# A change to a kernel

A Trainium2 kernel in raw Bass. Each change is traced through the code before it is run; then its result is given, and at the end why.

## The inputs

The reference program's inputs, by name, type and shape:

~~~text
x: float32 [3125, 128]
src: int32 [100000]
dst: int32 [100000]
edge_weight: float32 [100000]
L0_gnn_W1: float32 [3, 128, 128]
L0_gnn_b1: float32 [3, 128]
L0_gnn_W2: float32 [3, 128, 128]
L0_gnn_b2: float32 [3, 128]
L0_gnn_gamma: float32 [3, 128]
L0_gnn_beta: float32 [3, 128]
L1_gnn_W_in: float32 [128, 32]
L1_gnn_b_in: float32 [32]
L1_gnn_Wl0: float32 [32, 128]
L1_gnn_bl0: float32 [128]
L1_gnn_Wr0: float32 [32, 128]
L1_gnn_br0: float32 [128]
L1_gnn_att0: float32 [4, 32]
L1_gnn_bo0: float32 [128]
L1_gnn_g0: float32 [128]
L1_gnn_be0: float32 [128]
L1_gnn_Wl1: float32 [128, 128]
L1_gnn_bl1: float32 [128]
L1_gnn_Wr1: float32 [128, 128]
L1_gnn_br1: float32 [128]
L1_gnn_att1: float32 [4, 32]
L1_gnn_bo1: float32 [128]
L1_gnn_g1: float32 [128]
L1_gnn_be1: float32 [128]
L1_gnn_Wl2: float32 [128, 128]
L1_gnn_bl2: float32 [128]
L1_gnn_Wr2: float32 [128, 128]
L1_gnn_br2: float32 [128]
L1_gnn_att2: float32 [4, 32]
L1_gnn_bo2: float32 [128]
L1_gnn_g2: float32 [128]
L1_gnn_be2: float32 [128]
L1_gnn_W_out: float32 [128, 128]
L1_gnn_b_out: float32 [128]
L2_gnn_hyperedge_weight: float32 [625]
L2_gnn_W: float32 [128, 128]
L2_gnn_b: float32 [128]
L3_gnn_mW1: float32 [257, 128]
L3_gnn_mb1: float32 [128]
L3_gnn_mW2: float32 [128, 128]
L3_gnn_mb2: float32 [128]
L3_gnn_uW1: float32 [256, 128]
L3_gnn_ub1: float32 [128]
L3_gnn_ln_g: float32 [128]
L3_gnn_ln_b: float32 [128]
L3_gnn_uW2: float32 [128, 128]
L3_gnn_ub2: float32 [128]
~~~

## The kernel

This version passes the check below. Parts that the changes do not touch are left out, as marked.

~~~python
from contextlib import ExitStack
from itertools import count
import concourse.bass as bass
from concourse import mybir
F32 = mybir.dt.float32
BF16 = mybir.dt.bfloat16
F16 = mybir.dt.float16
I32 = mybir.dt.int32
ALU = mybir.AluOpType
ACT = mybir.ActivationFunctionType
AX_X = mybir.AxisListType.X
N = 3125
E = 100000
D = 128
HYPER = 625
HEADS, HID = 4, 32
P = 125
WIN = N // P
TILES = E // P
RROWS = 100
TPR = TILES // RROWS
HALF = 4
QUADS = TILES // HALF
RING = 20
STAGES = RING // HALF
HELD = 18
TEAMS = QUADS + WIN - 1
BLOCKS = 14
BSTEPS = TEAMS // BLOCKS
BT = BSTEPS * HALF
SIDE_BLOCKS = BLOCKS // 2
GROUP = BSTEPS // 4
# ... lines 33 to 35 left out
STEPS = TEAMS * HALF
PAIR = 2 * HALF
LOOPS = TEAMS // 2
AHEAD = 4
PAD = STEPS + AHEAD * HALF
ACCW = D + 2 * HEADS + 1
ROW = D + HEADS
# ... lines 43 to 62 stand in the diff
FIELDS = 6
COLS = FIELDS * SIDE
UNIT = 16
FIVE = 5
assert QUADS % RING == 0 and RING % HALF == 0 and TILES % HALF == 0
# ... lines 68 to 72 left out
        self.eng, self.sem, self.n = eng, sem, 0
# ... lines 74 to 77 left out
def each(ap, n):
    return ap.unsqueeze(2).broadcast_to([ap.shape[0], ap.shape[1], n])
# ... lines 80 to 85 left out
class Scope:
# ... lines 87 to 92 left out
    def __exit__(self, *a):
        self.ctx.close()
        if self.used:
            rest = list(self.nc.free_semaphores)
            self.nc.clear_and_free_semaphores(self.used)
            freed = [n for n in self.nc.free_semaphores if n not in rest]
            self.nc.reset_free_semaphores(rest + freed)
    def sb(self, name, shape, dt=F32):
        return self.ctx.enter_context(self.nc.sbuf_tensor(f"{name}_{self.stage}", shape, dt))
    def ps(self, name, shape, dt=F32):
        return self.ctx.enter_context(self.nc.psum_tensor(f"{name}_{self.stage}", shape, dt))
    def sem(self, name):
        self.used.append(self.nc.alloc_semaphore(f"{name}_{self.stage}"))
        return self.used[-1]
# ... lines 107 to 110 left out
PIECES = ((0, 112), (112, P))
def wide(eng, dst, src, sem):
    for lo, hi in PIECES:
        eng.dma_start(dst[lo:hi], src[lo:hi]).then_inc(sem, 16)
def load(nc, pairs):
    with Scope(nc) as sc:
# ... lines 117 to 119 left out
        def _(sp):
            for dst, src in pairs:
                sp.dma_start(dst, src, allow_slow_non_contiguous=dst.shape[0] * dst.shape[-1] < 1000).then_inc(loaded, 16)
            sp.wait_ge(loaded, 16 * len(pairs))
def move_nodes(nc, dst, src):
    with Scope(nc) as sc:
# ... lines 126 to 128 left out
        def _(sp):
            wide(sp, dst, src, moved)
            sp.wait_ge(moved, 16 * len(PIECES))
def to_features(nc, ident, src, width, dst):
    with Scope(nc) as sc:
        bank = sc.ps("bank", [128, GROUPS, 512])
# ... lines 135 to 149 left out
        bank = sc.ps("bank", [128, GROUPS, 512])
# ... lines 151 to 166 left out
        bank = sc.ps("bank", [128, GROUPS, 512])
# ... lines 168 to 192 left out
        bank = sc.ps("bank", [128, GROUPS, 512])
# ... lines 194 to 205 left out
def normalize(nc, y, eps, before=None, gain=None, shift=None, func=None, after=None, store=None):
    with Scope(nc) as sc:
# ... lines 208 to 213 left out
        stored = sc.sem("stored")
# ... lines 215 to 259 left out
def normalize_to_features(nc, g, y, gain, shift, func, dst, onto=False):
    with Scope(nc) as sc:
# ... lines 262 to 266 left out
        bank = sc.ps("bank", [128, GROUPS, 512])
# ... lines 268 to 270 left out
        part = lambda q: slice(4 * q * P, 4 * q * P + span(q))
# ... lines 272 to 316 left out
        for sem in pair:
            eng.sem_inc(sem, 1)
def before(i, unit=1):
# ... lines 320 to 322 left out
def landed(i, dmas=1):
    return 16 * dmas * (i + 1)
def hold(eng, sem, value, held_up):
    eng.wait_ge(sem, value)
    eng.sem_inc(held_up, 1)
def gather_rows(pool, i, p, table, rows, raw, now, key, shift, held_up, freed, fetched, staged, rows_in):
    for sem in freed:
# ... lines 330 to 332 left out
    pool.tensor_scalar(now[:, p, :], raw[:, p, :], float(shift), 0.0, ALU.add, ALU.max).then_inc(staged[p], 1)
    hold(pool, staged[p], done(i), held_up)
    for j in range(HALF):
        pool.indirect_dma_start(rows[:, p, j, 0:D], None, table,
                                bass.IndirectOffsetOnAxis(ap=now[:, p, j:j + 1], axis=0)).then_inc(rows_in[p], 16)
# ... lines 338 to 345 left out
def add_sums(dve, g, i, p, sums, width, summed, added):
    w = window_of(dve, g, 2 * i + p)
    dve.wait_ge(summed[p], done(i))
    dve.wait_ge(added[1 - p], before(i + p))
    row = g.acc[:, bass.ds(w, 1), 0:width]
    dve.tensor_tensor(row, row, sums[:, p:p + 1, 0:width], ALU.add).then_inc(added[p], 1)
def sum_steps(pe, i, p, onehot, values, sums, width, made, values_ready, summed, added):
    pe.wait_ge(made[p], done(i))
    for sem, count in values_ready:
        pe.wait_ge(sem[p], count)
    pe.wait_ge(added[p], before(i))
    for j in range(HALF):
        ins = pe.matmul(sums[:, p, 0:width], onehot[:, p, j, :], values[:, p, j, 0:width], start=j == 0, stop=j == HALF - 1)
# ... lines 359 to 361 left out
def neighbour_sums(nc, g, table, y):
    width = D + 1
    with Scope(nc) as sc:
        rows = sc.sb("rows", [P, 2, HALF, width])
        now = sc.sb("now", [P, 2, HALF], I32)
        raw = sc.sb("raw", [P, 2, HALF])
        held_up = sc.sem("held_up")
# ... lines 369 to 371 left out
        fetched, staged, rows_in, made, summed, added = (sc.sems(x) for x in ("fetched", "staged", "rows_in", "made", "summed", "added"))
        block = sc.block()
        @block.sync
        def _(sp):
            with sp.If(many_pairs(sp, g)):
                sp.dma_start(by_window(table), y[:, :, :]).then_inc(tabled, 16)
# ... lines 378 to 387 left out
        def _(dve):
            with dve.If(many_pairs(dve, g)):
                prime(dve, made, added)
                dve.memset(rows[:, :, :, D:width], 1.0).then_inc(ones_set, 1)
# ... lines 392 to 400 left out
        def _(pe):
            with pe.If(many_pairs(pe, g)):
                prime(pe, summed)
                pe.wait_ge(ones_set, 1)
                with pe.Fori(0, LOOPS) as i:
                    for p in range(2):
                        sum_steps(pe, i, p, onehot, rows, sums, width, made, [(rows_in, landed(i, HALF))], summed, added)
def begin(eng, *sems):
    for sem in sems:
# ... lines 410 to 417 stand in the diff
                hold(pool, staged[n], landed(i), held_up)
            hold(pool, kept, RING * i + q + 1, held_up)
# ... lines 420 to 426 stand in the diff
        last = sp.value_load(g.quad_done[0:1, bass.ds(quad, 1)], min_val=1 + AHEAD, max_val=TEAMS + AHEAD)
        sp.wait_ge(step_done, last)
        sp.sem_inc(kept, 1)
    def quads(i):
# ... lines 431 to 441 stand in the diff
            if q % HALF == HALF - 1:
                stage(q // HALF, STAGES * i + STAGES + q // HALF)
    sp.sem_inc(kept, RING)
    for n in range(STAGES):
        stage(n, n)
    quads(0)
    with sp.Fori(1, QUADS // RING) as i:
        quads(i)
    for n in range(STAGES):
        sp.wait_ge(staged[n], landed(QUADS // RING))
# ... lines 452 to 467 left out
class Steps:
    def __init__(self, eng, sem, base=0):
        self.eng, self.sem, self.base, self.n = eng, sem, base, 0
    def run(self, ins):
        ins.then_inc(self.sem, 1)
        self.n += 1
    def join(self):
        self.eng.wait_ge(self.sem, self.base + self.n)
    def __call__(self, ins):
# ... lines 477 to 483 stand in the diff
        hot_t = sc.sb("hot_t", [P, AHEAD, HALF * P], BF16)
        parts = sc.sb("parts", [P, 3, WIN, ROW], BF16)
        z = sc.sb("z", [P, 2, HALF, D])
        flat = z[:, :, :, :].rearrange("p a j f -> p (a j f)")
        zs, rest = (flat[:, 0:FIVE * f].rearrange("p (w f) -> p w f", f=f) for f in (D, ROW))
        places = (BT * HEADS, 2 * HALF * HEADS, 2 * HALF * ACCW, ROW)
        ends_at = [sum(places[:n + 1]) for n in range(len(places))]
        assert ends_at[-1] <= 2 * PAD
        logit, bent, values, picked = (g.both.bitcast(F32)[:, e - n:e] for n, e in zip(places, ends_at))
        logit = logit.rearrange("p (s h) -> p s h", h=HEADS)
# ... lines 494 to 501 stand in the diff
        wide_tail = BT * (2 * HEADS + 1)
        assert wide_tail + 3 * HEADS * P <= WIN * ROW
# ... lines 504 to 507 left out
        run = sc.sb("run", [HEADS, 2, BT])
# ... lines 509 to 515 left out
        zp = sc.ps("zp", [P, 2, HALF, 256])
        sums = sc.ps("sums", [P, 2, 512])
# ... lines 518 to 527 stand in the diff
        names = ("made", "tailed", "weighted", "closed", "accd", "turned", "ends_ready", "ends_turned", "carry_ready", "carry_turned", "shifted", "exped", "weights_turned", "faded")
        made, tailed, weighted, closed, accd, turned, ends_ready, ends_turned, carry_ready, carry_turned, shifted, exped, weights_turned, faded = (sc.sem(x) for x in names)
        rows_in = [sc.sem(f"rows_in{q}") for q in range(RING)]
        staged = [sc.sem(f"staged{n}") for n in range(STAGES)]
        hot_t_in, hot_in = ([sc.sem(f"{x}{q}") for q in range(AHEAD)] for x in ("hot_t_in", "hot_in"))
# ... lines 533 to 549 stand in the diff
            act.copy(warmed[:, :], g.eps[0:P, :]).then_inc(warm, 1)
            def load_spread(k, q):
# ... lines 552 to 556 left out
            def widen(c, m, i, q):
                act.wait_ge(hot_in[q], landed(m))
                act.wait_ge(closed, after(c, 2))
# ... lines 560 to 570 stand in the diff
                    act.wait_ge(stored, landed(t - 1, len(PIECES)))
                act.copy(picked, bank).then_inc(evicted, 1)
# ... lines 573 to 635 stand in the diff
                for q in range(AHEAD):
                    c = last + AHEAD * i + q
                    widen(c, last // AHEAD + i, i, q)
                    load_hot(c + 2, (q + 2) % AHEAD)
            for q in range(AHEAD):
                widen(TEAMS - AHEAD + q, TEAMS // AHEAD - 1, GROUP - 1, q)
                if q < 2:
                    load_hot(TEAMS - AHEAD + q + 2, q + 2)
# ... lines 644 to 650 stand in the diff
            pe.sem_inc(mixed, len(CUTS))
            def spread_rows(k, m, q, source):
# ... lines 653 to 655 left out
                pe.wait_ge(hot_t_in[q], landed(m))
# ... lines 657 to 665 left out
            def sum_rows(c, q):
# ... lines 667 to 669 left out
                pe.wait_ge(weighted, after(c))
# ... lines 671 to 674 left out
            def pick(t, r, bank=mixture):
                pe.wait_ge(noded, len(CUTS) * t + r + 1)
# ... lines 677 to 684 stand in the diff
                if late_pick is not None:
                    hold(pe, noded, len(CUTS) * (late_pick + 1), held_up_too)
                hold(pe, summed, after(BSTEPS * b + BSTEPS - 1), held_up_too)
                for h in range(HEADS):
                    ins = pe.transpose(turn[0:BT, 0, h * P:(h + 1) * P], logit[:, :, h], g.ident[0:P, 0:P])
                ins.then_inc(turned, 1)
                if late_pick is not None:
                    hold(pe, accd, after(BSTEPS * b - 1), held_up_too)
                    pick(late_pick, 0, late)
                hold(pe, ends_ready, b + 1, held_up_too)
                for k in range(2):
                    ins = pe.transpose(turn[0:HEADS, 1, k * BT:(k + 1) * BT], ends[:, k, :], g.ident[0:BT, 0:BT])
                ins.then_inc(ends_turned, 1)
                hold(pe, carry_ready, b + 1, held_up_too)
                for k in range(2):
                    ins = pe.transpose(turn[0:BT, 1, 2 * BT + k * HEADS:2 * BT + (k + 1) * HEADS], carry_t[:, k, :], g.ident[0:HEADS, 0:HEADS])
                ins.then_inc(carry_turned, 1)
                if late_pick is not None:
                    for r in range(1, len(CUTS)):
                        pick(late_pick, r, late)
                places = step_places(nc, pe, g, BSTEPS * b + BSTEPS + 1) if more else None
                hold(pe, exped, b + 1, held_up_too)
                for n, t in enumerate((weight, mx)):
                    for h in range(HEADS):
                        pe.transpose(turn[0:P, n, h * BT:(h + 1) * BT], t[:, h, :], g.ident[0:BT, 0:BT])
                pe.matmul(sums[:, 0, 256:256 + HEADS], slot[:, :], delta[:, :], start=True, stop=True).then_inc(weights_turned, 1)
                if late_pick is not None:
                    hold(pe, evicted, late_pick + 1, held_up_too)
                return places
            def four_steps(b, i, places=None, picking=True):
                for q in range(AHEAD):
                    k = BSTEPS * b + AHEAD * i + q
                    if q or not (isinstance(i, int) and i == 0):
                        sum_rows(k - BSTEPS - 1, (q - 1) % AHEAD)
# ... lines 719 to 746 stand in the diff
                    places = softmax(b - 1, picked_by=PICKS - 1, late_pick=PICKS - 1)
                else:
                    places = softmax(b - 1, picked_by=PICKS)
                four_steps(b, 0, places, False)
# ... lines 751 to 753 left out
            softmax(BLOCKS - 1, more=False)
            with pe.Fori(0, GROUP) as i:
                for q in range(AHEAD):
                    sum_rows(TEAMS - BSTEPS + AHEAD * i + q, q)
# ... lines 758 to 775 stand in the diff
                    link(dve.tensor_copy(parts[:, part, w:w + FIVE, :], left))
                    if part < 2:
                        link(dve.tensor_tensor(rest[:, :, :], left, parts[:, part, w:w + FIVE, :], ALU.subtract))
                    left = rest[:, :, :]
            dve.sem_inc(own_ready, 1)
            for w in range(0, WIN, FIVE):
                five = slice(w, w + FIVE)
                link(dve.tensor_tensor(zs, xl[:, five, 0:D], xr[:, five, 0:D], ALU.add))
# ... lines 784 to 789 stand in the diff
            def logits(k, i, q):
                p, s = q % 2, bass.ds(HALF * AHEAD * i + HALF * q, HALF)
# ... lines 792 to 797 left out
                dve.tensor_reduce(bent[:, p, :, :], z[:, p, :, :].rearrange("p j (h c) -> p j h c", h=HEADS), AX_X, ALU.add).then_inc(reduced, 1)
                yield
# ... lines 800 to 807 stand in the diff
                                  rows[:, bass.ds(at, 1), :, 0:D].rearrange("p a j (h c) -> p (a j) h c", h=HEADS),
                                  tail[:, bass.ds(HALF * AHEAD * i + HALF * q, HALF), 0:HEADS].unsqueeze(3).broadcast_to([P, HALF, HEADS, HID]), ALU.mult).then_inc(weighted, 1)
# ... lines 810 to 814 left out
            def softmax(b):
# ... lines 816 to 828 left out
                dve.sem_inc(ends_ready, 1)
# ... lines 830 to 839 left out
                dve.sem_inc(carry_ready, 1)
# ... lines 841 to 851 left out
                dve.sem_inc(shifted, 1)
                first = g.first[:, bass.ds(BT * b, BT)]
                dve.wait_ge(weights_turned, b + 1)
                s.run(dve.tensor_copy(tail[:, :, 0:HEADS], turn[0:P, 0, 0:HEADS * BT].rearrange("p (h s) -> p s h", h=HEADS)))
                s.run(dve.tensor_tensor(tail[:, :, HEADS:2 * HEADS], turn[0:P, 1, 0:HEADS * BT].rearrange("p (h s) -> p s h", h=HEADS), each(first, HEADS), ALU.mult))
                s.run(dve.tensor_copy(tail[:, :, 2 * HEADS:2 * HEADS + 1], first.unsqueeze(2)))
                w = window_of(dve, g, BSTEPS * b)
                dve.wait_ge(faded, b + 1)
                acc = g.acc[:, bass.ds(w, 1), :].rearrange("p w f -> p (w f)")
                body = acc[:, 0:D].rearrange("p (h c) -> p h c", h=HEADS)
                s.run(dve.tensor_tensor(body, body, fade[:, :].unsqueeze(2).broadcast_to([P, HEADS, HID]), ALU.mult))
# ... lines 863 to 868 stand in the diff
                    if picking:
# ... lines 870 to 878 stand in the diff
                first = isinstance(i, int) and i == 0
                for q in range(AHEAD):
                    k = BSTEPS * b + AHEAD * i + q
                    c = k - BSTEPS
                    if picking:
                        choose(b, i, q)
                    for stage, _ in enumerate(logits(k, i, q)):
                        if stage == 0:
                            if q == 0:
                                pairs = step_pairs(nc, dve, g, c)
                            weigh(c, i, q, pairs[q][0])
# ... lines 890 to 907 stand in the diff
                rest_of(b, False)
            last = TEAMS - BSTEPS
            def close(i):
                pairs = step_pairs(nc, dve, g, last + AHEAD * i)
# ... lines 912 to 922 left out
def message_sums(nc, g, table, at, pa, pb):
# ... lines 924 to 927 left out
    with Scope(nc) as sc:
        rows = sc.sb("rows", [P, RING, HALF, D])
        now = sc.sb("now", [P, STAGES, HALF * HALF], I32)
# ... lines 931 to 936 left out
        nodes = sc.sb("nodes", [P, WIN])
        srcs = sc.sb("srcs", [P, SET * P], F16)
        hot_n = at.bitcast(BF16)[0:P, 0:WIN * P].rearrange("p (w e) -> p w e", e=P)
# ... lines 940 to 950 left out
        kept, here = sc.sem("kept"), sc.sem("here")
        names = ("held_up", "step", "own_ready", "rows_ready", "made", "spread", "added", "active", "summed", "accd")
        held_up, step, own_ready, rows_ready, made, spread, added, active, summed, accd = (sc.sem(x) for x in names)
        srcs_in, laid, noded, mixed, evicted, fetching = (sc.sem(x) for x in ("srcs_in", "laid", "noded", "mixed", "evicted", "fetching"))
        stored = sc.sems("stored")
        fetched = [sc.sem(f"fetched{n}") for n in range(len(OFTEN))]
        rows_in = [sc.sem(f"rows_in{q}") for q in range(RING)]
        staged = [sc.sem(f"staged{n}") for n in range(STAGES)]
        hot_in, hot_t_in, ew_in = ([sc.sem(f"{x}{q}") for q in range(AHEAD)] for x in ("hot_in", "hot_t_in", "ew_in"))
        block = sc.block()
# ... lines 961 to 974 stand in the diff
            prime(act, stored)
# ... lines 976 to 982 left out
            def widen(k, m, q):
                act.wait_ge(hot_in[q], landed(m))
# ... lines 985 to 988 left out
            def apply(k, p):
                act.wait_ge(added, after(k))
                act.wait_ge(summed, after(k, 2))
                act.activation(values[:, p, :, 0:D], z[:, p, :, :], ACT.Silu).then_inc(active, 1)
            flat_srcs = g.more_src.rearrange("t e -> (t e)")
            def load_srcs(s):
                act.dma_start(srcs[:, :], flat_srcs[bass.ds(SET * P * s, SET * P)].partition_broadcast(P)).then_inc(srcs_in, 16)
            def lay(s):
                act.wait_ge(srcs_in, landed(s))
                if not (isinstance(s, int) and s == 0):
                    act.wait_ge(noded, 2 * SET * s)
                act.copy(spread_srcs[:, 0:SET * P], srcs[:, :]).then_inc(laid, 1)
            def load_next(s):
                act.wait_ge(laid, s)
                load_srcs(s)
            def store_picked(t, p):
                act.wait_ge(evicted, t + 1 + 2)
                wide(act, g.more_rows[bass.ds(t, 1), :, :].rearrange("a p f -> (a p) f"), picked[:, p, :], stored[p])
            def four_quads(k):
                return step_quads(nc, act, g, k)[0]
            def batch(b, storing=True, laying=True, loading=True, late=None, last=False):
                for i in range(2):
                    first = steps * b + AHEAD * i
                    if not (last and i == 1):
                        quads = four_quads(first + AHEAD - 1)
# ... lines 1014 to 1033 left out
            quads = four_quads(0)
# ... lines 1035 to 1053 left out
        def _(pe):
# ... lines 1055 to 1066 left out
            def pick(t, p, r):
                lo, hi = halves[r]
                pe.wait_ge(noded, 2 * t + r + 1)
                if r == 0:
                    pe.wait_ge(evicted, t + 1)
                for w in range(lo, hi):
                    ins = pe.matmul(mixture[:, p, 0:3 * D], hot_n[:, w, :], row_parts[:, w, :, :].rearrange("p k f -> p (k f)"), start=w == 0, stop=w == WIN - 1)
                ins.then_inc(mixed, 1)
# ... lines 1075 to 1106 left out
        def _(dve):
# ... lines 1108 to 1112 left out
            for w in range(0, WIN, FIVE):
                rest = pa[:, w:w + FIVE, :]
                for k in range(3):
# ... lines 1116 to 1118 left out
                    rest = left[0:P, :, :]
            dve.sem_inc(rows_ready, 1)
            def point(t, j, r):
                lo, hi = halves[r]
                dve.wait_ge(mixed, 2 * t + r + 1)
                src = spread_srcs[:, j * P:(j + 1) * P].unsqueeze(1).broadcast_to([P, hi - lo, P])
                dve.tensor_tensor(hot_n[:, lo:hi, :], src, each(nodes[:, lo:hi], P), ALU.is_equal).then_inc(noded, 1)
# ... lines 1126 to 1190 left out
def take_sums(dve, bank, chunks, plus, out, taken=None):
# ... lines 1192 to 1199 left out
def scatter_to_sources(nc, g, table, y, out, plus, first=None):
    wide = N + 1
    chunks = [(k, min(512, N - 512 * k)) for k in range((N + 511) // 512)]
    with Scope(nc) as sc:
        rows = sc.sb("rows", [P, 2, HALF, D])
        now = sc.sb("now", [P, 2, HALF], I32)
        raw = sc.sb("raw", [P, 2, HALF])
        held_up = sc.sem("held_up")
        parts = [sc.sb(f"part{k}", [P, 2, HALF, D], BF16) for k in range(3)]
        nodes = sc.sb("nodes", [P, wide], F16)
        hot = sc.sb("hot", [P, 2, wide], BF16)
        zero = sc.sb("zero", [P, 512], BF16)
        bank = sc.ps("bank", [128, len(chunks), 512])
        cleared, finished, noded = sc.sem("cleared"), sc.sem("finished"), sc.sem("noded")
# ... lines 1214 to 1216 left out
        fetched, staged, rows_in, hot_made, hot_used = (sc.sems(x) for x in ("fetched", "staged", "rows_in", "hot_made", "hot_used"))
        cut = [sc.sems(f"cut{k}") for k in range(3)]
# ... lines 1219 to 1295 left out
        nodes = sc.sb("nodes", [P, SIDE], F16)
# ... lines 1297 to 1303 left out
        bank = sc.ps("bank", [128, 2, 512])
        back = sc.ps("back", [P, AHEAD, 8, D], BF16)
        names = ("noded", "drawn", "cleared", "hot_made", "loaded", "hot_t_made", "turned", "placed", "held_up", "held_up_too")
        noded, drawn, cleared, hot_made, loaded, hot_t_made, turned, placed, held_up, held_up_too = (sc.sem(x) for x in names)
# ... lines 1308 to 1311 left out
        kept = lambda i: before(i, 16 * len(PIECES))
# ... lines 1313 to 1455 left out
def sums_from_counts(nc, g, pairs, counts, weight, x, out, plus):
    low = HYPER // P
    chunks = [(k, min(512, N - 512 * k)) for k in range((N + 511) // 512)]
    RISE, KEEP, KINDS = 6, 6, 5
# ... lines 1460 to 1465 left out
        rest = sc.sb("rest", [P, FIVE, D])
# ... lines 1467 to 1473 left out
        bank = sc.ps("bank", [128, len(chunks), 512])
# ... lines 1475 to 1478 left out
        step, cleared, hw_in, hw_cut, cut, owned, biased, finished, used, flagged, totalled = (sc.sem(k) for k in names)
        raised, digit, lower = ([sc.sem(f"{k}{f}") for f in range(FIELDS)] for k in ("raised", "digit", "lower"))
        stored = [sc.sem(f"stored{r}") for r in range(KEEP)]
# ... lines 1482 to 1583 left out
def cut_rows(dve, link, y, rest, parts, cut, count=WIN):
    for w in range(0, count, FIVE):
        rows, left = y[:, w:w + FIVE, :], rest[:, w:w + FIVE, :]
# ... lines 1587 to 1592 left out
def sums_to_sources(nc, g, table, pairs, y, out, plus=None, count=WIN, meanwhile=None):
    chunks = [(k, min(512, N - 512 * k)) for k in range((N + 511) // 512)]
    with Scope(nc) as sc:
        rest = sc.sb("rest", [P, WIN, D])
# ... lines 1597 to 1599 left out
        bank = sc.ps("bank", [128, len(chunks), 512])
        step, cleared, cut, finished = (sc.sem(x) for x in ("step", "cleared", "cut", "finished"))
# ... lines 1602 to 1636 left out
def sums_to_hyperedges(nc, g, table, pairs, y):
    low = HYPER // P
    with Scope(nc) as sc:
        rest = sc.sb("rest", [P, WIN, D])
# ... lines 1641 to 1645 left out
        turn = sc.ps("turn", [P, FIVE, 8, D], BF16)
        sums = sc.ps("sums", [P, 2, 512])
        step, cleared, cut, finished, counts_in = (sc.sem(x) for x in ("step", "cleared", "cut", "finished", "counts_in"))
# ... lines 1649 to 1701 left out
def prepare(nc, g, sc, src, dst, edge_weight, x, nodes):
# ... lines 1703 to 1712 left out
    g.both = sc.sb("both", [P, 2 * PAD], I32)
# ... lines 1714 to 1725 left out
    g.picked_src = nc.dram_tensor("picked_src", (PICKS + PER, P), F16, kind="Internal").ap()
    g.more_src = nc.dram_tensor("more_src", (MORE, P), F16, kind="Internal").ap()
# ... lines 1728 to 1730 left out
    with Scope(nc) as s1:
        rlen = E // RROWS
        LATER = WIN - 1
# ... lines 1734 to 1748 left out
        part = s1.sb("part", [LATER, 1])
# ... lines 1750 to 1753 left out
        pick = s1.sb("pick", [RROWS, TPR, STEPS], BF16)
# ... lines 1755 to 1766 left out
        src16 = s1.sb("src16", [RROWS, 2, P], F16)
        with Scope(nc) as s2:
# ... lines 1769 to 1771 left out
            sourced, src_cut, dst_parted, src_parted, ew_cut, ew_left, natural, tiled, picks, picked, kept, x_in, slotted, rows_turned, rows_kept, tabled, halved = (s2.sem(k) for k in names)
            bank = s2.ps("bank", [P, 8, 512])
# ... lines 1774 to 1779 left out
            def _(sp):
                sp.dma_start(dst_i[:, :], dst.rearrange("(r l) -> r l", l=rlen)).then_inc(dst_in, 16)
                sp.dma_start(pre_i[1:RROWS, :], dst[rlen - 1:E - 1].rearrange("(r l) -> r l", l=rlen)).then_inc(pre_in, 16)
                sp.dma_start(pre_i[0:1, 1:rlen], dst[0:rlen - 1].rearrange("(r l) -> r l", r=1)).then_inc(pre_in, 16)
                sp.dma_start(src_i[:, :], src.rearrange("(r l) -> r l", l=rlen)).then_inc(src_in, 16)
# ... lines 1785 to 1791 stand in the diff
                sp.dma_start(g.tile_src, tile_src[:, :]).then_inc(kept, 16)
# ... lines 1793 to 1799 stand in the diff
                pool.memset(pre_i[0:1, 0:1], -1).then_inc(pre_set, 1)
                pool.memset(g.ident[:, :], 0.0).then_inc(zeroed, 1)
# ... lines 1802 to 1809 left out
            def _(act):
                act.wait_ge(sourced, 1)
                act.copy(src_parts[0][:, :], src_row[:, :]).then_inc(src_cut, 1)
                act.wait_ge(ew_in, 16)
                act.copy(ew_parts[0][:, :], ew_row[:, :]).then_inc(ew_cut, 1)
                for k in range(1, 3):
                    act.wait_ge(ew_left, k)
                    act.copy(ew_parts[k][:, :], ew_rest[k - 1][:, :]).then_inc(ew_cut, 1)
                for m in range(0, FIFTEEN, 4):
                    n = min(4, FIFTEEN - m)
                    act.wait_ge(rows_turned, m // 8 + 1)
                    act.copy(slot_rows[:, m:m + n, :], bank[0:SIXTY, m // 4 % 2, 0:n * P].rearrange("p (m l) -> p m l", l=P)).then_inc(rows_kept, 1)
# ... lines 1822 to 1825 left out
            def _(dve):
# ... lines 1827 to 1842 left out
                last = dst_row[:, rlen - 1:rlen]
# ... lines 1844 to 1846 left out
                dve.sem_inc(bordered, 1)
                dve.wait_ge(src_in, 16)
                link(dve.tensor_copy(src_row[:, :], src_i[:, :]))
                dve.sem_inc(sourced, 1)
                link(dve.tensor_scalar(src16[:, :, :], src_row[:, :].rearrange("r (h e) -> r h e", h=2)[:, :, rlen // 2 - P:rlen // 2], float(-(N // 2)), None, ALU.add))
                dve.sem_inc(halved, 1)
                link(dve.tensor_copy(dst_parts[0][:, :], dst_row[:, :]))
                link(dve.tensor_tensor(dst_parts[1][:, :], dst_row[:, :], dst_parts[0][:, :], ALU.subtract))
                dve.sem_inc(dst_parted, 1)
# ... lines 1856 to 1865 left out
                dve.sem_inc(compared, 1)
# ... lines 1867 to 1869 left out
                dve.sem_inc(src_parted, 1)
# ... lines 1871 to 1921 left out
                lo, key, field = g.src_lo[:, 0:STEPS], g.src_key[:, 0:STEPS], got[:, :]
# ... lines 1923 to 1986 left out
        bank = s1.ps("bank", [128, 8, 512])
        step, turned, taken, cols_ready, cols_turned, kept = (s1.sem(x) for x in ("step", "turned", "taken", "cols_ready", "cols_turned", "kept"))
# ... lines 1989 to 2036 left out
def by_window(table):
    return table.rearrange("(w p) f -> p w f", p=P)
# ... lines 2039 to 2042 left out
        ft = sc.sb("ft", [128, N])
# ... lines 2044 to 2092 left out
        mixed = sc.sb("mixed", [D, D])
        bank = sc.ps("bank", [128, 8, 512])
# ... lines 2095 to 2146 left out
        ft = sc.sb("ft", [128, N])
        xr = sc.sb("xr", [P, WIN, ROW])
# ... lines 2149 to 2153 left out
        late = sc.sb("late", [P, D])
# ... lines 2155 to 2240 left out
        ft = sc.sb("ft", [128, N])
        w = sc.sb("w", [128, D])
        wt = sc.sb("wt", [128, D])
        last = sc.sb("last", [P, P])
# ... lines 2245 to 2255 left out
        scatter_to_sources(nc, g, table, he, ft, None, first=(g.weight[:, :], g.beyond[:, :]))
        with Scope(nc) as s1:
            root = s1.sb("root", [P, WIN])
            turn = s1.ps("turn", [128, 512])
# ... lines 2260 to 2306 left out
        sums_to_sources(nc, g, table, pairs, he, ft, count=low, meanwhile=far_edges)
# ... lines 2308 to 2340 left out
            bank = s1.ps("bank", [128, GROUPS, 512])
# ... lines 2342 to 2361 left out
            bank = s1.ps("bank", [128, GROUPS, 512])
# ... lines 2363 to 2385 left out
        bank = sc.ps("bank", [128, 8, 512])
        summed, taken, stored, moved, step, joined, spread, ready = (sc.sem(x) for x in ("summed", "taken", "stored", "moved", "step", "joined", "spread", "ready"))
# ... lines 2388 to 2428 left out
def program(nc, a, out, upto=4):
    table = nc.dram_tensor("node_table", (N, D), F32, kind="Internal").ap()
    rows = nc.dram_tensor("row_table", (N, ROW), F32, kind="Internal").ap()
# ... lines 2432 to 2469 left out
~~~

## The check

Each version is built for the chip and then run in the instruction-level simulator with its race detector on. The run must end, and the outputs must be finite and agree with the reference within bounds. A version can fail by a data race, a semaphore race, a deadlock, NaN or inf, wrong values, a read of memory that it has not written, or a refusal by the build. The simulator fills memory that was never written with NaN and refuses most reads of bytes that still belong to an earlier tile. The race detector takes semaphore waits and drains, with what follows from them, as order. Queue order serves between TensorE's matmuls and transposes, except in the row-tile case below; on another engine it does not order a compute instruction's write after an earlier compute instruction's read, whatever the distance. It also counts as data races, when nothing orders them, two engines on one PSUM bank and 32-partition quadrant, reads included; two matmuls from different row tiles of one tiling mode into one bank and quadrant; and two Pool instructions in which different Q7 cores both read or both write the same 16 partitions, the cores being counted from each operand's start partition. A wait on an engine's compute instruction covers its earlier compute instructions. Most reads of SBUF or PSUM bytes last written under another tensor's name are refused, padding included.

## Change 1, to the kernel above

~~~diff
--- before.py
+++ after.py
@@ -43,20 +43,18 @@
 BIG = 1.0e30
 ROUND = 12582912.0
 EPS = 1e-5
-PICK = 4
-PER = 4
-FIRST = 2
-PICKS = QUADS // PICK
-PICKED = tuple(range(PICK - 1, RING, PICK))
+PICKED = tuple(q for q in range(2, RING, 2) if q % 10)
+PER = 6
+PICKS = len(PICKED) * (QUADS // RING - 1)
 EVERY = 2
 MORE = QUADS // EVERY
 OFTEN = tuple(range(EVERY - 1, RING, EVERY))
 SET = AHEAD
 SETS = MORE // SET
-CUTS = ((0, 9), (9, 17), (17, WIN))
-LAST = (PICKS - FIRST) // PER
-IDLE = GROUP - PER
-assert RING % PICK == 0 and FIRST <= GROUP and IDLE in (0, 1) and E // RROWS == 2 * HALF * P and FIRST + PER * LAST == PICKS and LAST < BLOCKS - 1
+CUTS = ((0, 13), (13, WIN))
+LAST = PICKS // PER
+SLOTS = AHEAD - 1
+assert E // RROWS == 2 * HALF * P and PER * LAST == PICKS and LAST < BLOCKS - 1 and GROUP * SLOTS == 2 * PER and GROUP == AHEAD
 GROUPS = (WIN + 3) // 4
 CHUNK = 261
 SIDE = 2 * CHUNK
@@ -410,8 +408,8 @@
         eng.sem_inc(sem, AHEAD)
 def after(k, lag=0):
     return k - lag + 1 + AHEAD
-def gather_quads(pool, table, rows, now, held_up, staged, kept, rows_in, picks=()):
-    with pool.Fori(0, QUADS // RING) as i:
+def gather_quads(pool, table, rows, now, held_up, staged, kept, rows_in, picks, since):
+    def quads(i, picks):
         for q in range(RING):
             n, lane = q // HALF, HALF * (q % HALF)
             if q % HALF == 0:
@@ -420,7 +418,11 @@
             for j in range(HALF - 1 if q in picks else HALF):
                 pool.indirect_dma_start(rows[:, q, j, :], None, table,
                                         bass.IndirectOffsetOnAxis(ap=now[:, n, lane + j:lane + j + 1], axis=0)).then_inc(rows_in[q], 16)
-def pass_quads(sp, g, now, staged, rows_in, here, kept, step_done, held, picks, lead, fetch, fetched, fetching):
+    for i in range(since):
+        quads(i, ())
+    with pool.Fori(since, QUADS // RING) as i:
+        quads(i, picks)
+def pass_quads(sp, g, now, staged, rows_in, here, kept, step_done, held, picks, since, lead, fetch, fetched, fetching):
     def stage(n, group):
         sp.dma_start(now[:, n, :], g.tile_src[:, bass.ds(HALF * HALF * group, HALF * HALF)]).then_inc(staged[n], 16)
     def free(quad):
@@ -431,11 +433,12 @@
         for q in range(RING):
             if q >= held or not isinstance(i, int):
                 free(RING * i + q - held)
-            if q + lead in picks:
+            picking = not isinstance(i, int) or i >= since
+            if picking and q + lead in picks:
                 fetch(i, q + lead)
-            if q in picks:
-                hold(sp, rows_in[q], landed(i, HALF - 1), fetching)
-                sp.wait_ge(fetched[picks.index(q)], landed(i, len(PIECES)))
+            if picking and q in picks:
+                hold(sp, rows_in[q], landed(i, HALF - 1) + 16 * since, fetching)
+                sp.wait_ge(fetched[picks.index(q)], landed(i - since, len(PIECES)))
             else:
                 sp.wait_ge(rows_in[q], landed(i, HALF))
             sp.sem_inc(here, 1)
@@ -477,7 +480,7 @@
         self.run(ins)
         self.join()
 def attention(nc, g, table, xl, xr, ft, att, own_att, own_logit):
-    SOFT = 37
+    SOFT = 38
     with Scope(nc) as sc:
         rows = sc.sb("rows", [P, RING, HALF, ROW])
         now = sc.sb("now", [P, STAGES, HALF * HALF], I32)
@@ -494,8 +497,10 @@
         bent = bent.rearrange("p (a j h) -> p a j h", a=2, h=HEADS)
         values = values.rearrange("p (a j f) -> p a j f", a=2, f=ACCW)
         nodes = sc.sb("nodes", [P, WIN])
-        srcs = sc.sb("srcs", [P, GROUP * P], F16)
-        hot_n = ft[0:P, :].rearrange("p (w e) -> p w e", e=P)
+        hot_n = ft.bitcast(BF16)[0:P, 0:N].rearrange("p (w e) -> p w e", e=P)
+        srcs = ft.bitcast(F16)[0:P, 2 * N - PER * P:2 * N].rearrange("p (t e) -> p t e", e=P)
+        top = sc.sb("top", [P, WIN, ROW], BF16)
+        lower = xr.bitcast(BF16).rearrange("p w (k f) -> p w k f", f=ROW)
         hot = sc.sb("hot", [P, AHEAD, HALF * P], BF16)
         hot32 = sc.sb("hot32", [P, 2, HALF * P])
         spare = xl[:, :, :].rearrange("p w f -> p (w f)")
@@ -518,10 +523,10 @@
         turn = sc.ps("turn", [128, 2, 512])
         mixture = turn[0:P, 1, 0:ROW]
         late = sums[:, 1, 256:256 + ROW]
-        wide_srcs = turn[0:P, 0, 0:GROUP * P]
+        spread_nodes = turn[0:P, 0, 0:WIN]
         held_up_too = sc.sem("held_up_too")
-        srcs_in, laid, noded, mixed, evicted, stored, fetching, returned = (sc.sem(x) for x in ("srcs_in", "laid", "noded", "mixed", "evicted", "stored", "fetching", "returned"))
-        fetched = [sc.sem(f"fetched{n}") for n in range(RING // PICK)]
+        srcs_in, noded, mixed, evicted, stored, fetching, returned, cut = (sc.sem(x) for x in ("srcs_in", "noded", "mixed", "evicted", "stored", "fetching", "returned", "cut"))
+        fetched = [sc.sem(f"fetched{n}") for n in range(len(PICKED))]
         store = g.picked_rows
         names = ("held_up", "warm", "own_ready", "step", "soft", "here", "kept", "spread", "reduced", "scaled", "summed")
         held_up, warm, own_ready, step, soft, here, kept, spread, reduced, scaled, summed = (sc.sem(x) for x in names)
@@ -533,17 +538,20 @@
         block = sc.block()
         @block.gpsimd
         def _(pool):
-            gather_quads(pool, table, rows, now, held_up, staged, kept, rows_in, PICKED)
+            gather_quads(pool, table, rows, now, held_up, staged, kept, rows_in, PICKED, 1)
         @block.sync
         def _(sp):
             def fetch(i, q):
-                t = RING // PICK * i + q // PICK
+                n = PICKED.index(q)
+                t = len(PICKED) * (i - 1) + n
                 hold(sp, stored, landed(t, len(PIECES)), fetching)
-                wide(sp, rows[:, q, HALF - 1, :], store[bass.ds(t, 1), :, :].rearrange("a p f -> (a p) f"), fetched[q // PICK])
-            pass_quads(sp, g, now, staged, rows_in, here, kept, weighted, HELD, PICKED, 2, fetch, fetched, fetching)
+                wide(sp, rows[:, q, HALF - 1, :], store[bass.ds(t, 1), :, :].rearrange("a p f -> (a p) f"), fetched[n])
+            pass_quads(sp, g, now, staged, rows_in, here, kept, weighted, HELD, PICKED, 1, 2, fetch, fetched, fetching)
             sp.wait_ge(mixed, len(CUTS) * (PICKS + 1))
+            sp.wait_ge(srcs_in, landed(LAST))
             sp.dma_start(ft[:, :], g.features).then_inc(returned, 16)
-            sp.wait_ge(returned, 16)
+            wide(sp, xr[:, :, :], by_window(table), returned)
+            sp.wait_ge(returned, 16 * (1 + len(PIECES)))
         @block.scalar
         def _(act):
             begin(act, made, tailed)
@@ -560,11 +568,8 @@
                 act.copy(hot32[:, q % 2, :], hot[:, q, :]).then_inc(made, 1)
                 act.copy(values[:, q % 2, :, D:ACCW], tail[:, bass.ds(HALF * AHEAD * i + HALF * q, HALF), :]).then_inc(tailed, 1)
             flat_srcs = g.picked_src.rearrange("t e -> (t e)")
-            def load_srcs(t, n=PER):
-                act.dma_start(srcs[:, 0:n * P], flat_srcs[bass.ds(t * P, n * P)].partition_broadcast(P)).then_inc(srcs_in, 16)
-            def lay(m, n=PER):
-                act.wait_ge(srcs_in, landed(m))
-                act.copy(wide_srcs[:, 0:n * P], srcs[:, 0:n * P]).then_inc(laid, 1)
+            def load_srcs(b):
+                act.dma_start(srcs, flat_srcs[bass.ds(PER * P * b, PER * P)].partition_broadcast(P)).then_inc(srcs_in, 16)
             def store_picked(t, bank=mixture):
                 act.wait_ge(mixed, len(CUTS) * (t + 2))
                 if not (isinstance(t, int) and t == 0):
@@ -573,63 +578,45 @@
                 act.wait_ge(evicted, t + 1)
                 wide(act, store[bass.ds(t, 1), :, :].rearrange("a p f -> (a p) f"), picked, stored)
             def weigh(b, picking):
+                if picking:
+                    act.wait_ge(noded, len(CUTS) * PER * (b + 1))
+                    load_srcs(b + 1)
                 act.wait_ge(shifted, b + 1)
                 act.activation(weight[:, :, :], weight[:, :, :], ACT.Exp).then_inc(exped, 1)
                 if picking:
-                    store_picked(PER * b + PER - 1 + FIRST, late)
+                    store_picked(PER * b + PER - 1, late)
                 act.wait_ge(weights_turned, b + 1)
                 act.activation(fade[:, :], sums[:, 0, 256:256 + HEADS], ACT.Exp).then_inc(faded, 1)
                 act.wait_ge(soft, SOFT * b + SOFT)
-            load_srcs(0, FIRST)
+            def store_done(b, i, q):
+                last = SLOTS * i + q - 1
+                if q and last % 2 and last < 2 * (PER - 1):
+                    store_picked(PER * b + last // 2)
+            load_srcs(0)
             for q in range(2):
                 load_spread(q, q)
-            lay(0, FIRST)
-            act.wait_ge(laid, 1)
-            load_srcs(FIRST)
-            for t in range(FIRST):
-                store_picked(t)
-            lay(1)
-            act.wait_ge(laid, 2)
-            load_srcs(PER + FIRST)
-            def spreads(i):
+            for i in range(GROUP):
                 for q in range(AHEAD):
                     load_spread(AHEAD * i + q + 2, (q + 2) % AHEAD)
-            spreads(0)
-            if IDLE == 0:
-                store_picked(FIRST)
-            with act.Fori(1, GROUP - 1) as i:
-                spreads(i)
-                store_picked(i - IDLE + FIRST)
-            spreads(GROUP - 1)
+                    store_done(0, i, q)
             for q in range(2):
                 load_hot(q, q)
             weigh(0, True)
-            def group(b, i):
+            def group(b, i, picking):
                 for q in range(AHEAD):
                     k, c = BSTEPS * b + AHEAD * i + q, BSTEPS * b + AHEAD * i + q - BSTEPS
                     widen(c, GROUP * b + i - GROUP, i, q)
                     load_spread(k + 2, (q + 2) % AHEAD)
                     load_hot(c + 2, (q + 2) % AHEAD)
-            def lay_next(b):
-                lay(b + 1)
-                act.wait_ge(laid, b + 2)
-                load_srcs(PER * b + PER + FIRST)
+                    if picking:
+                        store_done(b, i, q)
             with act.Fori(1, LAST) as b:
-                if IDLE == 0:
-                    lay_next(b)
-                group(b, 0)
-                if IDLE == 0:
-                    store_picked(PER * b + FIRST)
-                else:
-                    lay_next(b)
-                with act.Fori(1, GROUP - 1) as i:
-                    group(b, i)
-                    store_picked(PER * b + i - IDLE + FIRST)
-                group(b, GROUP - 1)
+                for i in range(GROUP):
+                    group(b, i, True)
                 weigh(b, True)
             with act.Fori(LAST, BLOCKS) as b:
                 with act.Fori(0, GROUP) as i:
-                    group(b, i)
+                    group(b, i, False)
                 weigh(b, False)
             last = TEAMS - BSTEPS
             with act.Fori(0, GROUP - 1) as i:
@@ -644,7 +631,6 @@
             for q in range(2):
                 act.wait_ge(hot_t_in[q], landed(TEAMS // AHEAD))
             act.wait_ge(stored, landed(PICKS - 1, len(PIECES)))
-            act.wait_ge(srcs_in, landed(LAST + 1))
         @block.tensor
         def _(pe):
             begin(pe, spread, closed)
@@ -677,8 +663,12 @@
                 if r == 0 and not (isinstance(t, int) and t == 0):
                     pe.wait_ge(evicted, t)
                 for w in range(*CUTS[r]):
-                    ins = pe.matmul(bank, hot_n[:, w, :], xr[:, w, :], start=w == 0, stop=w == WIN - 1)
+                    for k, part in enumerate((top[:, w, :], lower[:, w, 0, :], lower[:, w, 1, :])):
+                        ins = pe.matmul(bank, hot_n[:, w, :], part, start=w == 0 and k == 0, stop=w == WIN - 1 and k == 2)
                 ins.then_inc(mixed, 1)
+            def pick_half(b, n):
+                if n < 2 * (PER - 1):
+                    pick(PER * b + n // 2, n % 2)
             def softmax(b, more=True, picked_by=None, late_pick=None):
                 if picked_by is not None:
                     hold(pe, evicted, picked_by, held_up_too)
@@ -719,28 +709,21 @@
                     if places is None:
                         places = step_places(nc, pe, g, k + 1)
                     if picking and q:
-                        pick(PER * b + i - IDLE + FIRST, q - 1)
+                        pick_half(b, SLOTS * i + q - 1)
                     spread_rows(k + 1, GROUP * b + i + (q + 1) // AHEAD, (q + 1) % AHEAD, places[q])
-            for t in range(FIRST):
-                for r in range(len(CUTS)):
-                    pick(t, r)
             pe.wait_ge(own_ready, 1)
             spread_rows(0, 0, 0, step_places(nc, pe, g, 0, 1)[0])
-            def spreads(i, picking):
+            pe.wait_ge(cut, 1)
+            for i in range(GROUP):
                 places = step_places(nc, pe, g, AHEAD * i + 1)
                 for q in range(AHEAD):
-                    if picking and q:
-                        pick(i - IDLE + FIRST, q - 1)
+                    if q:
+                        pick_half(0, SLOTS * i + q - 1)
                     spread_rows(AHEAD * i + q + 1, i + (q + 1) // AHEAD, (q + 1) % AHEAD, places[q])
-            spreads(0, IDLE == 0)
-            with pe.Fori(1, GROUP - 1) as i:
-                spreads(i, True)
-            spreads(GROUP - 1, False)
             with pe.Fori(1, LAST) as b:
-                four_steps(b, 0, softmax(b - 1, picked_by=PER * b + FIRST - 1, late_pick=PER * b + FIRST - 1), IDLE == 0)
-                with pe.Fori(1, GROUP - 1) as i:
+                four_steps(b, 0, softmax(b - 1, picked_by=PER * b - 1, late_pick=PER * b - 1))
+                for i in range(1, GROUP):
                     four_steps(b, i)
-                four_steps(b, GROUP - 1, None, False)
                 sum_rows(BSTEPS * b - 1, AHEAD - 1)
             for b in range(LAST, BLOCKS):
                 if b == LAST:
@@ -758,18 +741,18 @@
         @block.vector
         def _(dve):
             begin(dve, scaled, reduced, summed, weighted, accd)
-            def point(t, i, r):
+            def point(b, n):
+                j, r = n // 2, n % 2
                 lo, hi = CUTS[r]
-                dve.wait_ge(mixed, len(CUTS) * t + r + 1)
-                src = wide_srcs.rearrange("p (t e) -> p t e", e=P)[:, bass.ds(i, 1), :].broadcast_to([P, hi - lo, P])
-                dve.tensor_tensor(hot_n[:, lo:hi, :], src, each(nodes[:, lo:hi], P), ALU.is_equal).then_inc(noded, 1)
+                if n == 0:
+                    dve.wait_ge(srcs_in, landed(b))
+                dve.wait_ge(mixed, len(CUTS) * PER * b + n + 1)
+                src = srcs[:, j:j + 1, :].broadcast_to([P, hi - lo, P])
+                dve.tensor_tensor(hot_n[:, lo:hi, :], src, each(spread_nodes[:, lo:hi], P), ALU.is_equal).then_inc(noded, 1)
             link = Link(dve, step)
             link(dve.tensor_scalar(nodes[:, :], g.iota[0:P, 0:WIN], float(P), g.lane[:, :], ALU.mult, ALU.add))
             link(dve.tensor_scalar(nodes[:, :], nodes[:, :], float(-(N // 2)), None, ALU.add))
-            dve.wait_ge(laid, 1)
-            for t in range(FIRST):
-                for r in range(len(CUTS)):
-                    point(t, t, r)
+            link(dve.tensor_copy(spread_nodes, nodes[:, :]))
             for w in range(0, WIN, FIVE):
                 left = xl[:, w:w + FIVE, :]
                 for part in range(3):
@@ -784,6 +767,14 @@
                 link(dve.scalar_tensor_tensor(out=zs, in0=zs, scalar=0.2, in1=zs, op0=ALU.mult, op1=ALU.max))
                 link(dve.tensor_tensor(zs, zs, rows_of(att, FIVE), ALU.mult))
                 link(dve.tensor_reduce(own_logit[:, five, :], zs.rearrange("p w (h c) -> p w h c", h=HEADS), AX_X, ALU.add))
+            for w in range(0, WIN, FIVE):
+                five = slice(w, w + FIVE)
+                link(dve.tensor_copy(top[:, five, :], xr[:, five, :]))
+                link(dve.tensor_tensor(rest[:, :, :], xr[:, five, :], top[:, five, :], ALU.subtract))
+                link(dve.tensor_copy(lower[:, five, 0, :], rest[:, :, :]))
+                link(dve.tensor_tensor(rest[:, :, :], rest[:, :, :], lower[:, five, 0, :], ALU.subtract))
+                link(dve.tensor_copy(lower[:, five, 1, :], rest[:, :, :]))
+            dve.sem_inc(cut, 1)
             link(dve.memset(g.acc[:, :, :], 0.0))
             link(dve.memset(state[:, :], -BIG))
             link(dve.memset(carry_t[:, :, :], -BIG))
@@ -800,8 +791,8 @@
                 dve.wait_ge(reduced, after(k))
                 dve.tensor_tensor(logit[:, s, :], bent[:, p, :, :], zp[:, p, :, D:ROW], ALU.add).then_inc(summed, 1)
             def choose(b, i, q):
-                if q < len(CUTS):
-                    point(PER * b + i - IDLE + FIRST, i - IDLE, q)
+                if q < SLOTS:
+                    point(b, SLOTS * i + q)
             def weigh(c, i, q, at):
                 dve.wait_ge(closed, after(c, 2))
                 dve.tensor_tensor(values[:, q % 2, :, 0:D].rearrange("p j (h c) -> p j h c", h=HEADS),
@@ -863,6 +854,7 @@
                 s.run(dve.tensor_tensor(acc[:, D:D + HEADS], acc[:, D:D + HEADS], fade[:, :], ALU.mult))
                 s.run(dve.tensor_tensor(acc[:, D + HEADS:D + 2 * HEADS], acc[:, D + HEADS:D + 2 * HEADS], sums[:, 0, 256:256 + HEADS], ALU.subtract))
                 s.join()
+                s(dve.tensor_copy(spread_nodes, nodes[:, :]))
                 assert s.n == SOFT, s.n
             def alone(i, picking):
                 for q in range(AHEAD):
@@ -870,9 +862,7 @@
                         choose(0, i, q)
                     for _ in logits(AHEAD * i + q, i, q):
                         pass
-            dve.wait_ge(laid, 2)
-            alone(0, IDLE == 0)
-            with dve.Fori(1, GROUP) as i:
+            for i in range(GROUP):
                 alone(i, True)
             softmax(0)
             def both(b, i, picking):
@@ -890,18 +880,18 @@
                         elif q > 1 or not first:
                             add_team(c - 2, (q - 2) % AHEAD, pairs[q][1])
             def rest_of(b, picking):
-                with dve.Fori(1, GROUP) as i:
-                    both(b, i, picking)
+                if picking:
+                    for i in range(1, GROUP):
+                        both(b, i, True)
+                else:
+                    with dve.Fori(1, GROUP) as i:
+                        both(b, i, False)
                 ws = windows_of(nc, dve, g, BSTEPS * b - 2, 2)
                 for q in range(2):
                     add_team(BSTEPS * b - 2 + q, q + 2, ws[q])
                 softmax(b)
             with dve.Fori(1, LAST) as b:
-                if IDLE == 0:
-                    dve.wait_ge(laid, b + 2)
-                both(b, 0, IDLE == 0)
-                if IDLE:
-                    dve.wait_ge(laid, b + 2)
+                both(b, 0, True)
                 rest_of(b, True)
             with dve.Fori(LAST, BLOCKS) as b:
                 both(b, 0, False)
@@ -961,14 +951,14 @@
         batches = TEAMS // steps
         @block.gpsimd
         def _(pool):
-            gather_quads(pool, table, rows, now, held_up, staged, kept, rows_in, OFTEN)
+            gather_quads(pool, table, rows, now, held_up, staged, kept, rows_in, OFTEN, 0)
         @block.sync
         def _(sp):
             def fetch(i, q):
                 n = OFTEN.index(q)
                 sp.wait_ge(stored[n % 2], before(len(OFTEN) // 2 * i + n // 2 + 1, 16 * len(PIECES)))
                 wide(sp, rows[:, q, HALF - 1, :], g.more_rows[bass.ds(len(OFTEN) * i + n, 1), :, :].rearrange("a p f -> (a p) f"), fetched[n])
-            pass_quads(sp, g, now, staged, rows_in, here, kept, added, HALF, OFTEN, 1, fetch, fetched, fetching)
+            pass_quads(sp, g, now, staged, rows_in, here, kept, added, HALF, OFTEN, 0, 1, fetch, fetched, fetching)
         @block.scalar
         def _(act):
             begin(act, made, active)
@@ -1785,7 +1775,8 @@
                 sp.dma_start(ew_row[:, :], edge_weight.rearrange("(r l) -> r l", l=rlen)).then_inc(ew_in, 16)
                 wide(sp, x[:, :, :], by_window(nodes), x_in)
                 sp.wait_ge(halved, 1)
-                sp.dma_start(g.picked_src[0:PICKS, :], src16[1:RROWS:2, 1, :]).then_inc(kept, 16)
+                for n, q in enumerate(PICKED):
+                    sp.dma_start(g.picked_src[n:PICKS:len(PICKED), :], src16[(RING + q) // 2:RROWS:RING // 2, 0, :]).then_inc(kept, 16)
                 sp.dma_start(g.picked_src[PICKS:PICKS + PER, :], src16[0:PER, 0, :]).then_inc(kept, 16)
                 sp.dma_start(g.more_src, src16[:, 1, :]).then_inc(kept, 16)
                 sp.wait_ge(tiled, 1)
@@ -1793,7 +1784,7 @@
                 sp.wait_ge(ew_cut, 3)
                 for k in range(3):
                     sp.dma_start(g.ew_rows[k, :].rearrange("(r l) -> r l", l=rlen), ew_parts[k][:, :]).then_inc(kept, 16)
-                sp.wait_ge(kept, 16 * 7)
+                sp.wait_ge(kept, 16 * (len(PICKED) + 6))
                 sp.wait_ge(x_in, 16 * len(PIECES))
             @block.gpsimd
             def _(pool):
~~~

### Trace

1. The hunks, in order.
- Constants: PICKED, PER, PICKS, CUTS, LAST, SLOTS. `E // RROWS` is unchanged.
- `gather_quads` and `pass_quads` gain `since`; `rows`, `rows_in` and `fetched` are touched.
- `attention` head: SOFT is 38. `hot_n` and `srcs` become 16-bit views of `ft`, `top` is new, `lower` is a view of `xr`, and `spread_nodes` lies in `turn` bank 0. `cut` replaces `laid`, and `fetched` has 8 entries.
- Pool and SP: new fetch index and an `xr` restore.
- ACT: `load_srcs`, `store_done` and `weigh`, with loops unrolled.
- PE: three matmuls per window, and `pick_half`.
- DVE: `point`, the `xr` cut, the `spread_nodes` copies, and unrolled loops.
- `message_sums` passes `since` 0. `prepare` issues nine DMAs into `picked_src`.

2. Constants. TILES is 800, QUADS 200, TEAMS 224, BSTEPS 16 and GROUP 4. PICKED is (2,4,6,8,12,14,16,18), so PICKS is 8·9 = 72 and LAST is 12, below 13. GROUP·SLOTS is 12 = 2·PER. Every assertion holds.

3. `prepare`. Row r of `src16` covers quads 2r and 2r+1; half 0 ends with the last tile of quad 2r. For q=2, `(RING + q) // 2` is 11, giving rows 11, 21, ..., 91: nine. For q=18 the rows are 19, ..., 99: nine. `n:72:8` is also nine rows. Quad 22 lands at index 0, as `fetch` expects for i=1, n=0. `kept` counts 8 picked, 1 spare, 1 more, 1 tile and 3 ew DMAs, which is 14 and equals `len(PICKED) + 6`.

4. Ring counts. In trip 0, `picking` is false and four gathers give `landed(0,4)` = 64. In trip 1 a picked slot has 64+48 = 112, and the wait is 96+16 = 112. In trip 9 it is 64+9·48 = 496 against 480+16 = 496. `fetched` waits `landed(i - since, 2)`: 32 at trip 1, 288 at trip 9. With `since` 0 these reduce to the old formulas. Can the fetch overwrite a live row? The fetch for slot q runs at q-2, after `free(RING * i + q - held)`. That frees quad 20i+q-20, the slot's previous occupant.

5. Can SP wait for a pick that needs SP to move on? Quad Q's fetch blocks `here` for quad Q-2, and a step k needs quads no later than k. Pick 71 is quad 198, blocking at 196. It is the late pick of block 11, stored in `weigh(11)` around step 192. Pick 65 (quad 184, blocked at 182) is stored by step 176, pick 59 (166) by 160, pick 47 (136) by 128. The ordinary pick 70 (quad 196) is stored near step 189. The margin is never used up.

6. `mixed` and `noded`. PE starts `mixed` at 2. `point(b, n)` waits 12b+n+1, so half 12b+n-2, the previous user of the same part of `hot_n`, is complete. PE waits `noded` at 2t+r+1 = 12b+n+1. DVE does n at q = n%3; PE does it at q = n%3+1. For n=11, DVE waits for half 9, which PE issues at i=3, q=1; halves 10 and 11 go to `softmax`, since `pick_half` stops at n<10. At the end `mixed` is 2+144 = 146, and SP waits 2·73 = 146.

7. Does ACT evict in time? `store_done` fires at last = 1, 3, 5, 7, 9, giving picks 0 to 4 of the block. ACT's step for half 2j+1 needs `widen` and loads that PE's earlier steps permit, and `load_spread` comes before the store, so PE's next pick wait on `evicted` is met. The late pick is stored in `weigh`, after `exped`, and PE's closing `hold(pe, evicted, late_pick + 1, ...)` follows. `store_picked` waits for the previous store before `picked` is overwritten.

8. `srcs`. `load_srcs(b + 1)` follows `noded` ≥ 12(b+1), so all twelve reads are done. Loads 0 to 12 give 208 = `landed(12)`; load 12 reads rows 72 to 77, which `prepare` writes. `hot_n` takes 16-bit columns 0 to 3124, `srcs` 5500 to 6249: disjoint. Shape is a question: `srcs` is [125,6,125], while the broadcast source is [125,750]. The elements agree in number and order. The earlier code used two dimensions on both sides. Whether the builder compares shapes is not shown, and neither is whether a handle's `bitcast` accepts `rearrange` without a slice. Both remain as residual risk, not findings.

9. `spread_nodes` in `turn` bank 0: does PE write there beside a DVE read? PE writes that bank in `softmax`, after `hold(pe, summed, ...)` for the block's last step. That `summed` is posted by a DVE instruction later than the block's last `point`. DVE rewrites it after `weights_turned` and `s.join()`, and `s(...)` joins again before the next `point`. The next PE write waits on the following block's `summed`. The tensor is fp32, a 4-byte dtype as the Trainium skill requires for VectorE writes to PSUM, and `point` has a single PSUM input. `SOFT` grows by exactly one.

10. `xr` cut. `top` copies, `rest` subtracts, then `lower[..., 0, :]` overwrites `xr[:, five, :]`, no longer needed by that slice; every instruction is joined by `link`. The own-logit reads of `xr` come earlier. Three bf16 parts carry 24 bits and `hot_n` is exactly 0 or 1, so the product is the fp32 row. PE waits `cut` before its first pick.

11. PSUM accumulation. `start` is set only at w=0, k=0, and `stop` at w=24, k=2. Between halves of an ordinary pick nothing else writes `turn` bank 1: `softmax` first holds `evicted` at 6b-1, covering picks through 6b-2. The late pick uses `sums` bank 1 after `accd`, and the transposes between its halves go to `turn`. Its eviction ends before `sum_rows` resumes.

12. Restore. SP writes `ft` and `xr` after the last `mixed`, which covers `hot_n` and `lower` reads by PE and, through `noded`, DVE's `srcs` reads. `xr` comes from `table`, whose rows the picks replace one for one, so it holds the same values. SP waits 16·3 = 48. Readers of `xr` inside left-out lines cannot be checked.

13. Unrolling. `four_steps(b, i)` with integer i = 1 to 3 still runs `sum_rows` at q=0, since the test excludes only i=0. `both` behaves alike with `first` false. More register loads appear per loop body; their allocation is left out. SBUF grows by 6600-1000 = 5600 bytes per partition; the total cannot be formed.

14. Weighing. Every count and reuse traced closes. The riskiest new access is the PSUM-resident `spread_nodes`, closed by `weights_turned`, `hold(pe, summed, ...)` and the joins before and after its copy. What remains is a possible build refusal over the DMA shapes, registers or space. The forecast is a pass.

Verdict before the run: it passes the check (chance of passing: 72 in 100).

### Result

The version passed the check. It also gave the right result on a Trainium2 chip.

## Why change 1 passed

A near version failed with a data race:

~~~text
RaceCondition: Single-core race (core 0)
WRITE(turn_35) without proper synchronization with prior op READ(turn_35) which is DVE instruction #1965, but this WRITE is only synchronized with DVE instructions through #1964.
Prior Instruction I-15792 : DVE TensorCopy wait:S[weights_turned_35]>=1 out=[dt.float32@xl_28_set:[[3300, 125], [9, 64], [1, 4]]] in=[dt.float32@turn_35_set:[[1024, 125], [1, 64], [64, 4]]]  update:S[soft_35]++1
Current Instruction I-15795 : DVE TensorCopy out=[dt.float32@turn_35_set:[[1024, 125], [1, 25]]] in=[dt.float32@nodes_35_set:[[25, 125], [1, 25]]]  update:S[soft_35]++1
~~~

From that version to this one:

~~~diff
--- before.py
+++ after.py
@@ -847,5 +847,4 @@
                 s.run(dve.tensor_tensor(tail[:, :, HEADS:2 * HEADS], turn[0:P, 1, 0:HEADS * BT].rearrange("p (h s) -> p s h", h=HEADS), each(first, HEADS), ALU.mult))
                 s.run(dve.tensor_copy(tail[:, :, 2 * HEADS:2 * HEADS + 1], first.unsqueeze(2)))
-                s.run(dve.tensor_copy(spread_nodes, nodes[:, :]))
                 w = window_of(dve, g, BSTEPS * b)
                 dve.wait_ge(faded, b + 1)
@@ -856,4 +855,5 @@
                 s.run(dve.tensor_tensor(acc[:, D + HEADS:D + 2 * HEADS], acc[:, D + HEADS:D + 2 * HEADS], sums[:, 0, 256:256 + HEADS], ALU.subtract))
                 s.join()
+                s(dve.tensor_copy(spread_nodes, nodes[:, :]))
                 assert s.n == SOFT, s.n
             def alone(i, picking):
~~~

The place most easily broken is the per-block refresh of `spread_nodes`, a view of `turn` bank 0. DVE itself reads that region just before: `s.run(dve.tensor_copy(tail[:, :, 0:HEADS], turn[0:P, 0, 0:HEADS * BT]...` covers columns 0 to 255, and the copy writes columns 0 to 24.

In the passing version `s.join()` stands first. It waits on `soft` for every counted instruction, that read included; then `s(dve.tensor_copy(spread_nodes, nodes[:, :]))` issues the write and joins again, so the next block's `point` reads finished data. PE's transposes into the bank are covered by `weights_turned`, and its next write there follows `hold(pe, summed, ...)`.

The near version issued the write by `s.run` directly after the last `tail` copy, three instructions after that read, with no wait on the read between. The message names the pair: write I-15795 against read I-15792, both DVE, synchronized only through #1964, one short of #1965. The shapes match: the read is 64 by 4 columns of `turn_35`, the write 25.

The rule comes from the check: outside TensorE, queue order does not order a compute instruction's write after an earlier compute instruction's read, at any distance. Whether the near version would go wrong on a chip was not run.

The trace in hindsight. Step 9 decided it: "DVE rewrites it after `weights_turned` and `s.join()`, and `s(...)` joins again". It names the right lines but not the same-engine read of `turn` bank 0 that the join protects.

Step 6 holds when recounted: PE does half n at q = n%3+1, so half 9 falls at i=3, q=1, and halves 10 and 11 go to `softmax`.

The pass settles step 8's doubts about shapes and `bitcast`, and step 13's about registers and space. Steps 12 and 13 rested partly on left-out lines.

To carry over. When a change adds a VectorE write into a PSUM region that the same engine has just read, look for a semaphore wait or an explicit drain covering that read before the write, and one covering the write before the same engine's next read.
